# Queries and keys of both layers kept in fp32, with scores computed by one fp32 matmul per head instead of three fp16 products

A Trainium2 kernel in raw Bass, reviewed for correctness before it was run.

## The reference

~~~python
import numpy as np
import jax
import jax.numpy as jnp
def _softmax(x, axis=-1):
    return jax.nn.softmax(x, axis=axis)
def _gelu(x):
    return jax.nn.gelu(x, approximate=True)
def _silu(x):
    return jax.nn.silu(x)
def _sigmoid(x):
    return jax.nn.sigmoid(x)
def _layernorm(x, axis=-1, eps=1e-5):
    m = jnp.mean(x, axis=axis, keepdims=True)
    v = jnp.var(x, axis=axis, keepdims=True)
    return (x - m) / jnp.sqrt(v + eps)
def _scatter_add(tgt, idx, src, axis=0):
    return tgt.at[idx].add(src)
def _segment_sum(src, seg, n):
    return jax.ops.segment_sum(src, seg, n)
kernel_name = 'mk_adj_seq_d2_adj_256_de14f3'
def setup_inputs(seed: int = 0):
    np.random.seed(seed)
    _w = jnp.asarray
    def _rec_inputs():
        import jax
        import jax.numpy as jnp
        _gk = jax.random.key(seed)
        x = -0.0005207 + 1.001 * jax.random.normal(jax.random.fold_in(_gk, 1), (128, 128, 256), jnp.float32)
        _a = jax.random.bernoulli(jax.random.fold_in(_gk, 2), 0.0625, (128, 128, 128))
        adj = _a.astype(jnp.int32)
        return x, adj
    x, adj = _rec_inputs()
    def _L0_gnn_setup():
        import jax, jax.numpy as jnp
        import numpy as np
        B, N, D = (8, 1024, 256)
        H = 8
        DH = D // H
        R = 4
        FF = 1024
        EPS = 1e-05
        def _lin(k, fan_in, shape):
            return jax.random.normal(k, shape, jnp.float32) * (1.0 / np.sqrt(fan_in))
        def _ln(x, g, b):
            m = x.mean(-1, keepdims=True)
            v = ((x - m) ** 2).mean(-1, keepdims=True)
            return (x - m) * jax.lax.rsqrt(v + EPS) * g + b
        key = jax.random.key(seed)
        ks = jax.random.split(key, 16)
        src = jax.random.normal(ks[0], (B, N, D), jnp.float32)
        adj_matrix = jax.random.randint(ks[1], (B, N, N), 0, 5, dtype=jnp.int32)
        Wq = _lin(ks[2], D, (D, D))
        bq = jnp.zeros((D,), jnp.float32)
        Wk = _lin(ks[3], D, (D, D))
        bk = jnp.zeros((D,), jnp.float32)
        Wv = _lin(ks[4], D, (R, D, D))
        bv = jnp.zeros((R, D), jnp.float32)
        Wo = _lin(ks[5], D, (D, D))
        bo = jnp.zeros((D,), jnp.float32)
        W1 = _lin(ks[6], D, (D, FF))
        b1 = jnp.zeros((FF,), jnp.float32)
        W2 = _lin(ks[7], FF, (FF, D))
        b2 = jnp.zeros((D,), jnp.float32)
        g1 = jnp.ones((D,), jnp.float32)
        beta1 = jnp.zeros((D,), jnp.float32)
        g2 = jnp.ones((D,), jnp.float32)
        beta2 = jnp.zeros((D,), jnp.float32)
        return dict(src=src, adj_matrix=adj_matrix, Wq=Wq, bq=bq, Wk=Wk, bk=bk, Wv=Wv, bv=bv, Wo=Wo, bo=bo, W1=W1, b1=b1, W2=W2, b2=b2, g1=g1, beta1=beta1, g2=g2, beta2=beta2)
    _L0_gnn_all = _L0_gnn_setup()
    _L0_gnn_in = {k: v for k, v in _L0_gnn_all.items() if k in ('Wq', 'bq', 'Wk', 'bk', 'Wv', 'bv', 'Wo', 'bo', 'W1', 'b1', 'W2', 'b2', 'g1', 'beta1', 'g2', 'beta2', )}
    del _L0_gnn_all
    def _L1_gnn_setup():
        import jax, jax.numpy as jnp
        import numpy as np
        ALPHA = 0.2
        EPS = 1e-05
        NEG = -9000000000000000.0
        H, DH = (8, 32)
        def _layernorm(x, g, b):
            mu = jnp.mean(x, axis=-1, keepdims=True)
            var = jnp.mean(jnp.square(x - mu), axis=-1, keepdims=True)
            return (x - mu) * jax.lax.rsqrt(var + EPS) * g + b
        key = jax.random.key(seed)
        ks = jax.random.split(key, 6)
        w, n, d = (4, 2048, 256)
        feats = jax.random.normal(ks[0], (w, n, d), dtype=jnp.float32)
        adj = jax.random.randint(ks[1], (w, n, n), 0, 2, dtype=jnp.int32)
        adj = adj.at[:, jnp.arange(n), jnp.arange(n)].set(1)
        s = 0.06
        Wq = jax.random.normal(ks[2], (d, H * DH), dtype=jnp.float32) * s
        Wk = jax.random.normal(ks[3], (d, H * DH), dtype=jnp.float32) * s
        Wv = jax.random.normal(ks[4], (d, H * DH), dtype=jnp.float32) * s
        Wffn = jax.random.normal(ks[5], (H * DH, H * DH + d), dtype=jnp.float32) * 0.05
        g1 = jnp.ones((H * DH,), jnp.float32)
        b1 = jnp.zeros((H * DH,), jnp.float32)
        g2 = jnp.ones((H * DH,), jnp.float32)
        b2 = jnp.zeros((H * DH,), jnp.float32)
        return {'features': feats, 'adj': adj, 'Wq': Wq, 'Wk': Wk, 'Wv': Wv, 'Wffn': Wffn, 'g1': g1, 'b1': b1, 'g2': g2, 'b2': b2}
    _L1_gnn_all = _L1_gnn_setup()
    _L1_gnn_in = {k: v for k, v in _L1_gnn_all.items() if k in ('Wq', 'Wk', 'Wv', 'Wffn', 'g1', 'b1', 'g2', 'b2', )}
    del _L1_gnn_all
    return {
        "x": x,
        "adj": adj,
        "L0_gnn_Wq": _L0_gnn_in["Wq"],
        "L0_gnn_bq": _L0_gnn_in["bq"],
        "L0_gnn_Wk": _L0_gnn_in["Wk"],
        "L0_gnn_bk": _L0_gnn_in["bk"],
        "L0_gnn_Wv": _L0_gnn_in["Wv"],
        "L0_gnn_bv": _L0_gnn_in["bv"],
        "L0_gnn_Wo": _L0_gnn_in["Wo"],
        "L0_gnn_bo": _L0_gnn_in["bo"],
        "L0_gnn_W1": _L0_gnn_in["W1"],
        "L0_gnn_b1": _L0_gnn_in["b1"],
        "L0_gnn_W2": _L0_gnn_in["W2"],
        "L0_gnn_b2": _L0_gnn_in["b2"],
        "L0_gnn_g1": _L0_gnn_in["g1"],
        "L0_gnn_beta1": _L0_gnn_in["beta1"],
        "L0_gnn_g2": _L0_gnn_in["g2"],
        "L0_gnn_beta2": _L0_gnn_in["beta2"],
        "L1_gnn_Wq": _L1_gnn_in["Wq"],
        "L1_gnn_Wk": _L1_gnn_in["Wk"],
        "L1_gnn_Wv": _L1_gnn_in["Wv"],
        "L1_gnn_Wffn": _L1_gnn_in["Wffn"],
        "L1_gnn_g1": _L1_gnn_in["g1"],
        "L1_gnn_b1": _L1_gnn_in["b1"],
        "L1_gnn_g2": _L1_gnn_in["g2"],
        "L1_gnn_b2": _L1_gnn_in["b2"],
    }
def reference(x, adj, L0_gnn_Wq, L0_gnn_bq, L0_gnn_Wk, L0_gnn_bk, L0_gnn_Wv, L0_gnn_bv, L0_gnn_Wo, L0_gnn_bo, L0_gnn_W1, L0_gnn_b1, L0_gnn_W2, L0_gnn_b2, L0_gnn_g1, L0_gnn_beta1, L0_gnn_g2, L0_gnn_beta2, L1_gnn_Wq, L1_gnn_Wk, L1_gnn_Wv, L1_gnn_Wffn, L1_gnn_g1, L1_gnn_b1, L1_gnn_g2, L1_gnn_b2):
    import jax
    import jax.numpy as jnp
    def _L0_gnn_ref(src, adj_matrix, Wq, bq, Wk, bk, Wv, bv, Wo, bo, W1, b1, W2, b2, g1, beta1, g2, beta2):
        import jax, jax.numpy as jnp
        import numpy as np
        B, N, D = (8, 1024, 256)
        H = 8
        DH = D // H
        R = 4
        FF = 1024
        EPS = 1e-05
        def _lin(k, fan_in, shape):
            return jax.random.normal(k, shape, jnp.float32) * (1.0 / np.sqrt(fan_in))
        def _ln(x, g, b):
            m = x.mean(-1, keepdims=True)
            v = ((x - m) ** 2).mean(-1, keepdims=True)
            return (x - m) * jax.lax.rsqrt(v + EPS) * g + b
        Bb, Nn, Dm = src.shape
        h, dh = (H, Dm // H)
        q = (src @ Wq + bq).reshape(Bb, Nn, h, dh).transpose(0, 2, 1, 3)
        k = (src @ Wk + bk).reshape(Bb, Nn, h, dh).transpose(0, 2, 1, 3)
        scores = jnp.einsum('bhid,bhjd->bhij', q, k) / np.sqrt(dh)
        attn = jax.nn.softmax(scores, axis=-1)
        out = jnp.zeros_like(q)
        for r in range(Wv.shape[0]):
            v_r = (src @ Wv[r] + bv[r]).reshape(Bb, Nn, h, dh).transpose(0, 2, 1, 3)
            mask = (adj_matrix == r)[:, None]
            out = out + jnp.einsum('bhij,bhjd->bhid', attn * mask, v_r)
        attn_out = out.transpose(0, 2, 1, 3).reshape(Bb, Nn, Dm) @ Wo + bo
        x = _ln(src + attn_out, g1, beta1)
        ff = jax.nn.gelu(x @ W1 + b1, approximate=False) @ W2 + b2
        return _ln(x + ff, g2, beta2)
    def _L1_gnn_ref(features, adj, Wq, Wk, Wv, Wffn, g1, b1, g2, b2):
        import jax, jax.numpy as jnp
        import numpy as np
        ALPHA = 0.2
        EPS = 1e-05
        NEG = -9000000000000000.0
        H, DH = (8, 32)
        def _layernorm(x, g, b):
            mu = jnp.mean(x, axis=-1, keepdims=True)
            var = jnp.mean(jnp.square(x - mu), axis=-1, keepdims=True)
            return (x - mu) * jax.lax.rsqrt(var + EPS) * g + b
        w, n, d = features.shape
        def heads(x):
            return x.reshape(w, n, H, DH).transpose(0, 2, 1, 3)
        q = heads(features @ Wq)
        k = heads(features @ Wk)
        v = heads(features @ Wv)
        e = jnp.einsum('whqd,whkd->whqk', q, k)
        e = jnp.where(e >= 0, e, ALPHA * e)
        attn = jax.nn.softmax(jnp.where(adj[:, None] > 0, e, NEG), axis=-1)
        h = jnp.einsum('whqk,whkd->whqd', attn, v)
        h = h.transpose(0, 2, 1, 3).reshape(w, n, H * DH)
        out = _layernorm(h, g1, b1)
        out = jnp.concatenate([out, features], axis=-1) @ Wffn.T
        out = _layernorm(out, g2, b2)
        return out + features
    x = _L0_gnn_ref(x, adj, L0_gnn_Wq, L0_gnn_bq, L0_gnn_Wk, L0_gnn_bk, L0_gnn_Wv, L0_gnn_bv, L0_gnn_Wo, L0_gnn_bo, L0_gnn_W1, L0_gnn_b1, L0_gnn_W2, L0_gnn_b2, L0_gnn_g1, L0_gnn_beta1, L0_gnn_g2, L0_gnn_beta2)
    x = _L1_gnn_ref(x, adj, L1_gnn_Wq, L1_gnn_Wk, L1_gnn_Wv, L1_gnn_Wffn, L1_gnn_g1, L1_gnn_b1, L1_gnn_g2, L1_gnn_b2)
    return x
_drawn_inputs = setup_inputs
def setup_inputs(seed=0):
    import zlib
    import numpy as np
    out = dict(_drawn_inputs(seed))
    spreads = {'L0_gnn_bq': (0.0, 0.376),
     'L0_gnn_bk': (0.0, 0.8),
     'L0_gnn_bv': (0.0, 0.1),
     'L0_gnn_bo': (0.0, 0.1),
     'L0_gnn_b1': (0.0, 0.1),
     'L0_gnn_b2': (0.0, 0.1),
     'L0_gnn_g1': (1.0, 0.2),
     'L0_gnn_beta1': (0.0, 0.1),
     'L0_gnn_g2': (1.0, 0.2),
     'L0_gnn_beta2': (0.0, 0.1),
     'L1_gnn_g1': (1.0, 0.2),
     'L1_gnn_b1': (0.0, 0.1),
     'L1_gnn_g2': (1.0, 0.2),
     'L1_gnn_b2': (0.0, 0.1)}
    factors = {}
    for name, (base, spread) in spreads.items():
        noise = np.random.default_rng([zlib.crc32(name.encode()), seed]).standard_normal(out[name].shape)
        drawn = base * np.exp(spread * noise) if base else spread * noise
        out[name] = jnp.asarray(drawn.astype(out[name].dtype))
    for name, factor in factors.items():
        out[name] = (out[name] * factor).astype(out[name].dtype)
    return out
~~~

## The kernel before

This version passed the check below.

Parts that the change does not touch are left out, as marked.

~~~python
from contextlib import ExitStack
import concourse.bass as bass
from concourse import mybir
F32 = mybir.dt.float32
F16 = mybir.dt.float16
I32 = mybir.dt.int32
ALU = mybir.AluOpType
ACT = mybir.ActivationFunctionType
AX_X = mybir.AxisListType.X
P = 128
G = 2
T = G * P
HEADS = 8
DH = 32
ROWS = P // DH
REL = 4
EPS = 1e-5
ALPHA = 0.2
NEG = -9e15
BANK = 512
BANKS = 8
CONSTANTS = 8
PE_BANKS = [
    ("xT0", 7, 0, "xT0_lo", 1, 1),
    ("adjT", 0, 0, "adjT_sb", 1, 1),
    ("h_0", 2, 2, "h_gelu", 4, 1),
    ("h_1", 4, 2, "h_gelu", 4, 2),
    ("oT1", 5, 4, "oT1_affine", 1, 1),
    ("h_2", 7, 2, "h_gelu", 4, 3),
    ("h_3", 2, 2, "h_gelu", 4, 4),
    ("q0", 6, 0, "q0_lo", 1, 1),
    ("s1_0", 1, 3, "s1_masked", 4, 1),
    ("s1_1", 5, 3, "s1_masked", 4, 2),
    ("s1_2", 0, 3, "s1_masked", 4, 3),
    ("s1_3", 4, 3, "s1_masked", 4, 4),
    ("o0_0", 7, 1, "o0_added", 2, 1),
    ("o0_1", 1, 1, "o0_added", 2, 2),
    ("k0", 5, 0, "k0_lo", 1, 1),
    ("w", 0, 4, "w_normed", 1, 1),
    ("f", 2, 2, "f_added", 1, 1),
    ("oT0", 4, 1, "oT0_lo", 1, 1),
    ("pT1_0", 7, 3, "pT1_lo", 4, 1),
    ("pT1_1", 5, 3, "pT1_lo", 4, 2),
    ("v0_0", 3, 0, "v0_lo", 4, 1),
    ("y0", 1, 1, "y0_added", 1, 1),
    ("pT1_2", 4, 3, "pT1_lo", 4, 3),
    ("pT1_3", 2, 3, "pT1_lo", 4, 4),
    ("s0_0", 7, 0, "p0_exp", 4, 1),
    ("s0_1", 0, 0, "p0_exp", 4, 2),
    ("s0_2", 5, 0, "p0_exp", 4, 3),
    ("s0_3", 6, 0, "p0_exp", 4, 4),
    ("xT1", 4, 2, "xT1_lo", 1, 1),
    ("v0_1", 2, 0, "v0_lo", 4, 2),
    ("v0_2", 1, 0, "v0_lo", 4, 3),
    ("v0_3", 7, 0, "v0_lo", 4, 4),
    ("o1_0", 4, 3, "o1_scaled", 2, 1),
    ("o1_1", 0, 3, "o1_scaled", 2, 2),
    ("q1", 3, 2, "q1_lo", 1, 1),
    ("yT0", 0, 1, "yT0_lo", 1, 1),
    ("pT0_0", 2, 0, "pT0_lo", 4, 1),
    ("pT0_1", 4, 0, "pT0_lo", 4, 2),
    ("pT0_2", 1, 0, "pT0_lo", 4, 3),
    ("pT0_3", 5, 0, "pT0_lo", 4, 4),
    ("k1", 6, 2, "k1_lo", 1, 1),
    ("v1", 3, 2, "v1_lo", 1, 1),
]
SEMAPHORES = {
    "pe": ["xT0_ps", "adjT_ps", "s1_ps", "h_ps", "o0_ps", "w_ps", "q0_ps", "k0_ps", "oT0_ps", "pT1_ps",
           "f_ps", "s0_ps", "v0_ps", "y0_ps", "xT1_ps", "o1_ps", "q1_ps", "k1_ps", "v1_ps", "yT0_ps",
           "pT0_ps", "oT1_ps"],
    "act": ["xT0_hi", "adjT_sb", "q0_hi", "k0_hi", "v0_hi", "p0_exp", "pT0_hi", "o0_half", "oT0_hi", "yT0_hi",
            "h_gelu", "h_hi", "xT1_hi", "q1_hi", "k1_hi", "v1_hi", "p1_exp", "pT1_hi", "oT1_affine", "oT1_hi",
            "w_normed"],
    "dve": ["xT0_lo", "q0_lo", "k0_lo", "v0_lo", "p0_max", "pT0_lo", "p0_masked", "o0_recip", "o0_added",
            "oT0_lo", "y0_added", "y0_stats", "y0_mean", "y0_normed", "yT0_lo",
            "f_added", "f_stats", "f_mean", "f_normed", "xT1_lo", "q1_lo", "k1_lo", "v1_lo",
            "adj1_mask", "s1_masked", "s1_leaky", "p1_max", "pT1_lo", "o1_recip", "o1_scaled", "o1_stats",
            "o1_mean", "o1_normed", "w_stats", "w_mean"],
    "pool": ["adj0_f", "adj0_masks", "p0_masked_too", "o0_scaled", "x_plus_bo", "y0_eps", "y0_rstd", "x1_scaled", "x1_ready",
             "x1_plus_b2", "h_lo", "f_eps", "f_rstd", "x2_scaled", "x2_ready", "o1_eps", "o1_rstd", "oT1_lo",
             "w_eps", "w_rstd", "w_product", "w_shift", "x2_plus_b", "out_scaled", "out_ready"],
    "dma": ["x_in_0", "x_in_1", "adj0_in", "adj1_in", "out_stored"],
}
def build(nc, a, out):
    x_d, adj_d = a["x"], a["adj"]
    B, N, D = x_d.shape
    FF = a["L0_gnn_W1"].shape[1]
    PAIRS = B // G
    KC = D // P
    FC = FF // P
    C = HEADS // ROWS
    V = REL * D
    SCALE = 1.0 / float(DH) ** 0.5
    assert N == P and D == HEADS * DH and B % (2 * G) == 0 and KC == C == 2
    with ExitStack() as ctx:
        def sb(name, shape, dt=F32):
            return ctx.enter_context(nc.sbuf_tensor(name, [P] + shape, dt))
        bank = [ctx.enter_context(nc.psum_tensor(f"bank{i}", [P, BANK], F32)) for i in range(BANKS)]
# ... lines 99 to 110 left out
        minus_half, minus_one = (sb(n, [G]) for n in ("minus_half", "minus_one"))
        x_sb = [sb(f"x_sb{u}", [G, D]) for u in range(2)]
        xbo = [sb(f"xbo{u}", [G, D]) for u in range(2)]
        adj0_i = sb("adj0_i", [G, P], I32)
        adj0_f = sb("adj0_f", [G, P])
        adjT = sb("adjT", [G, P])
        rel_mask = sb("rel_mask", [G, REL, P], F16)
        adj1_i = sb("adj1_i", [G, P], I32)
        neg_mask = sb("neg_mask", [G, P])
        xT0, q0, k0, oT0, yT0, q1, k1, oT1 = (
            sb(n, [2, KC, T], F16) for n in ("xT0", "q0", "k0", "oT0", "yT0", "q1", "k1", "oT1"))
        xT1 = [sb(f"xT1_{u}", [2, KC, T], F16) for u in range(2)]
        v0 = sb("v0", [G, REL * HEADS, 2, DH], F16)
        p0 = sb("p0", [ROWS, G, C, P])
        p0_nmax = sb("p0_nmax", [ROWS, G, C])
        p0_sum, p0_rsum = (sb(n, [G, C, ROWS]) for n in ("p0_sum", "p0_rsum"))
        pT0 = [sb(f"pT0_{g}", [2, HEADS, P], F16) for g in range(G)]
        pm0 = [sb(f"pm0_{g}", [2, REL, HEADS, P], F16) for g in range(G)]
        o0 = sb("o0", [G, D])
        o0_lo = sb("o0_lo", [G, D])
# ... lines 131 to 150 left out
        s_vectors = ctx.enter_context(nc.semaphore("vectors_landed"))
        s_const = ctx.enter_context(nc.semaphore("constants_set"))
        s_scaled = ctx.enter_context(nc.semaphore("weights_scaled"))
        s_hi = ctx.enter_context(nc.semaphore("weights_hi"))
        s_lo = ctx.enter_context(nc.semaphore("weights_lo"))
        s_ffnT = ctx.enter_context(nc.semaphore("wffn_transposed"))
        s_apart = ctx.enter_context(nc.semaphore("waits_apart"))
# ... lines 158 to 160 left out
        staged = {}
        def place(name, buf, at, chunks, cols):
            staged[name] = buf[:, at:at + chunks * cols].rearrange("p (k n) -> p k n", k=chunks)
            return at + chunks * cols
# ... lines 165 to 180 left out
        with nc.Block() as block:
# ... lines 182 to 192 left out
            landed_w = {n: ctx.enter_context(nc.semaphore(n + "_landed")) for n in staged}
# ... lines 194 to 265 left out
        S = {name: ctx.enter_context(nc.semaphore(name)) for names in SEMAPHORES.values() for name in names}
# ... lines 267 to 310 left out
        with nc.Block() as block:
# ... lines 312 to 340 left out
            def _(pe):
# ... lines 342 to 346 left out
                def project_T(o, w, xT, c):
                    return products(o, [([w[:, s, k, c * P:(c + 1) * P] for s in range(2)],
                                         [xT[:, s, k] for s in range(2)]) for k in range(KC)])
                def rows_of(w, xT, g, cols, at=0):
                    return [([xT[:, s, k, g * P:(g + 1) * P] for s in range(2)], [w[:, s, at + k, cols] for s in range(2)])
                            for k in range(w.shape[2] // (2 if w is wffn else 1))]
# ... lines 353 to 358 left out
                def transpose_x(m, u, n):
                    if bank_read("xT0", n):
                        pe.wait_ge(*bank_read("xT0", n))
                    pe.wait_ge(S[f"x_in_{u}"], landed(m, u))
                    transpose_rows(ps("xT0"), x_sb[u]).then_inc(S["xT0_ps"], 1)
                def transpose_adj(m, n):
                    if bank_read("adjT", n):
# ... lines 366 to 370 left out
                def queries_keys_0(m, n, job, w):
                    if bank_read(job, n):
                        pe.wait_ge(*bank_read(job, n))
                    pe.wait_ge(S["xT0_lo"], m + 1)
                    for c in range(KC):
                        last = project_T(ps(job)[:, c * T:(c + 1) * T], w, xT0, c)
                    last.then_inc(S[job + "_ps"], 1)
                def values_0(m, n, i):
                    g, cols = i // 2, slice(i % 2 * BANK, (i % 2 + 1) * BANK)
                    if bank_read(f"v0_{i}", n):
                        pe.wait_ge(*bank_read(f"v0_{i}", n))
                    nc.tensor.matmul(ps(f"v0_{i}")[:], ones16[:], bv_rows[:, cols], start=True, stop=False)
                    products(ps(f"v0_{i}")[:], rows_of(wv0, xT0, g, cols), first=False).then_inc(S["v0_ps"], 1)
                def scores(layer, q, k, m, n):
                    found = filter(None, (bank_before(f"s{layer}_{r}", n) for r in range(ROWS)))
                    for name, (per, ahead) in dict(sorted((name, (per, ahead)) for name, per, ahead in found)).items():
                        if name not in (f"q{layer}_lo", f"k{layer}_lo"):
                            pe.wait_ge(S[name], per * n + ahead)
                    pe.wait_ge(S[f"q{layer}_lo"], m + 1)
                    pe.wait_ge(S[f"k{layer}_lo"], m + 1)
                    for g in range(G):
                        for c in range(C):
                            at = (g * C + c) * P
                            for j, (s, t) in enumerate(((0, 0), (0, 1), (1, 0))):
                                for r in range(ROWS):
                                    rows = slice(r * DH, (r + 1) * DH)
                                    last = nc.tensor.matmul(
                                        ps(f"s{layer}_{r}")[:, at:at + P], q[rows, s, c, g * P:(g + 1) * P],
                                        k[rows, t, c, g * P:(g + 1) * P], start=(j == 0), stop=(j == 2),
                                        tile_position=(r * DH, 0))
                    last.then_inc(S[f"s{layer}_ps"], 1)
                def transpose_probs(layer, p, m, n, g):
                    pe.wait_ge(S[f"p{layer}_exp"], 4 * m + 4)
                    for c in range(C):
                        i = g * C + c
                        if bank_read(f"pT{layer}_{i}", n):
                            pe.wait_ge(*bank_read(f"pT{layer}_{i}", n))
                        for r in range(ROWS):
                            last = nc.tensor.transpose(ps(f"pT{layer}_{i}")[:, r * P:(r + 1) * P], p[:, r, g, c], ident[:])
                        last.then_inc(S[f"pT{layer}_ps"], 1)
                def attend_0(m, n, g):
                    if bank_read(f"o0_{g}", n):
                        pe.wait_ge(*bank_read(f"o0_{g}", n))
                    pe.wait_ge(S["p0_masked"], 12 * m + 6 * g + 6)
                    pe.wait_ge(S["p0_masked_too"], 4 * m + 2 * g + 2)
                    pe.wait_ge(S["v0_lo"], 4 * m + 2 * g + 2)
                    for hd in range(HEADS):
                        o = ps(f"o0_{g}")[:, hd * 2 * DH:(hd + 1) * 2 * DH]
# ... lines 419 to 425 left out
                def transpose_attention_0(m, n):
                    if bank_read("oT0", n):
                        pe.wait_ge(*bank_read("oT0", n))
                    pe.wait_ge(S["o0_scaled"], m + 1)
                    transpose_rows(ps("oT0"), o0).then_inc(S["oT0_ps"], 1)
                def output_projection(m, n):
                    if bank_read("y0", n):
# ... lines 433 to 437 left out
                def transpose_x1(m, n):
                    if bank_read("yT0", n):
                        pe.wait_ge(*bank_read("yT0", n))
                    pe.wait_ge(S["x1_ready"], m + 1)
                    transpose_rows(ps("yT0"), x1).then_inc(S["yT0_ps"], 1)
                def hidden(m, n, i):
                    if bank_read(f"h_{i}", n):
# ... lines 445 to 555 left out
            def _(act):
                copy = ACT.Copy
                def x_high(m):
                    act.wait_ge(S["xT0_ps"], m + 1)
                    if past(m):
                        act.wait_ge(S["v0_ps"], 4 * m)
                    nc.scalar.activation(flat(xT0[:, 0]), ps("xT0")[:], copy).then_inc(S["xT0_hi"], 1)
                def adj_out(m):
                    act.wait_ge(S["adjT_ps"], m + 1)
                    if past(m):
                        act.wait_ge(S["adj0_masks"], m)
                    nc.scalar.activation(flat(adjT[:]), ps("adjT")[:, 0:T], copy).then_inc(S["adjT_sb"], 1)
                def gelu(m, i):
                    act.wait_ge(S["h_ps"], 4 * m + i + 1)
                    if past(m):
                        act.wait_ge(S["h_lo"], 4 * m + i - 3)
                    for c in (2 * i, 2 * i + 1):
                        last = nc.scalar.activation(h_f[:, c], ps(f"h_{i}")[:, (c % 2) * T:(c % 2 + 1) * T],
                                                    ACT.Gelu, bias=bff_col[:, c:c + 1])
                    last.then_inc(S["h_gelu"], 1)
                def hidden_high(m, i):
                    if past(m):
                        act.wait_ge(S["f_ps"], m)
                    act.wait_ge(S["h_gelu"], 4 * m + i + 1)
                    nc.scalar.activation(h[:, 0, 2 * i:2 * i + 2], h_f[:, 2 * i:2 * i + 2], copy).then_inc(S["h_hi"], 1)
                def exp_1(m, r):
                    act.wait_ge(S["p1_max"], 4 * m + r + 1)
                    for g in range(G):
                        for c in range(C):
                            last = nc.scalar.activation(p1[:, r, g, c], p1[:, r, g, c], ACT.Exp,
                                                        bias=p1_nmax[:, r, g, c:c + 1])
                    last.then_inc(S["p1_exp"], 1)
                def exp_0(m, r):
                    if past(m):
                        act.wait_ge(S["pT0_ps"], 4 * m)
                        act.wait_ge(S["o0_recip"], m)
                    act.wait_ge(S["p0_max"], 4 * m + r + 1)
                    for g in range(G):
                        for c in range(C):
                            at = (g * C + c) * P
                            last = nc.scalar.activation(p0[:, r, g, c], ps(f"s0_{r}")[:, at:at + P], ACT.Exp,
                                                        bias=p0_nmax[:, r, g, c:c + 1], accum_out=p0_sum[:, g, c, r:r + 1])
                    last.then_inc(S["p0_exp"], 1)
                def queries_keys_high_0(m, name, tile, col):
                    act.wait_ge(S[name + "_ps"], m + 1)
                    if past(m):
                        act.wait_ge(S["s0_ps"], m)
                    for c in range(KC):
                        last = nc.scalar.activation(tile[:, 0, c], ps(name)[:, c * T:(c + 1) * T], ACT.Identity,
                                                    bias=col[:, c:c + 1])
                    last.then_inc(S[name + "_hi"], 1)
                def attention_half_0(m, g):
                    act.wait_ge(S["o0_ps"], 2 * m + g + 1)
                    if past(m):
                        act.wait_ge(S["o0_added"], 2 * m + g - 1)
                    nc.scalar.activation(by_head(o0_lo[:, g]), halves_0(g)[:, :, 1], copy).then_inc(S["o0_half"], 1)
                def attention_high_0(m):
                    act.wait_ge(S["oT0_ps"], m + 1)
                    if past(m):
                        act.wait_ge(S["y0_ps"], m)
                    nc.scalar.activation(flat(oT0[:, 0]), ps("oT0")[:], copy).then_inc(S["oT0_hi"], 1)
                def probs_high_1(m, g):
                    for c in range(C):
                        i = g * C + c
                        act.wait_ge(S["pT1_ps"], 4 * m + i + 1)
                        if past(m):
                            act.wait_ge(S["o1_ps"], 2 * m + g - 1)
                        nc.scalar.activation(flat(pT1[:, 0, g, head_cols(c)]), ps(f"pT1_{i}")[:], copy).then_inc(S["pT1_hi"], 1)
                def values_high_0(m, i):
                    act.wait_ge(S["v0_ps"], 4 * m + i + 1)
                    if past(m):
                        act.wait_ge(S["o0_ps"], 2 * m + i // 2 - 1)
                    nc.scalar.activation(value_part(i, 0), by_head(ps(f"v0_{i}")), copy).then_inc(S["v0_hi"], 1)
                def x2_high(m, u):
                    act.wait_ge(S["xT1_ps"], m + 1)
                    if past(m - 1):
                        act.wait_ge(S["w_ps"], m - 1)
                        act.wait_ge(S["v1_ps"], m - 1)
                    nc.scalar.activation(flat(xT1[u][:, 0]), ps("xT1")[:], copy).then_inc(S["xT1_hi"], 1)
                def queries_keys_high_1(m, name, tile):
                    act.wait_ge(S[name + "_ps"], m + 1)
                    if past(m):
                        act.wait_ge(S["s1_ps"], m)
                    nc.scalar.activation(flat(tile[:, 0]), ps(name)[:], copy).then_inc(S[name + "_hi"], 1)
                def values_high_1(m):
                    act.wait_ge(S["v1_ps"], m + 1)
                    if past(m):
                        act.wait_ge(S["o1_ps"], 2 * m)
                    for g in range(G):
                        last = nc.scalar.activation(v1[:, 0, g, :, 0:DH],
                                                    ps("v1")[:, g * D:(g + 1) * D].rearrange("p (h d) -> p h d", d=DH), copy)
                    last.then_inc(S["v1_hi"], 1)
                def x1_high(m):
                    act.wait_ge(S["yT0_ps"], m + 1)
                    if past(m):
                        act.wait_ge(S["h_ps"], 4 * m)
                    nc.scalar.activation(flat(yT0[:, 0]), ps("yT0")[:], copy).then_inc(S["yT0_hi"], 1)
                def probs_high_0(m, g):
                    for c in range(C):
                        i = g * C + c
                        act.wait_ge(S["pT0_ps"], 4 * m + i + 1)
                        if past(m):
                            act.wait_ge(S["p0_masked"], 12 * m + 6 * g - 6)
                        nc.scalar.activation(flat(pT0[g][:, 0, head_cols(c)]), ps(f"pT0_{i}")[:], copy).then_inc(S["pT0_hi"], 1)
                def last_rows_normed(m):
                    act.wait_ge(S["w_shift"], m + 1)
# ... lines 662 to 667 left out
                def attention_affine_1(m):
# ... lines 669 to 671 left out
                    for c in range(KC):
                        last = nc.scalar.activation(oT1_f[:, c], ps("oT1")[:, c * T:(c + 1) * T], ACT.Identity,
                                                    scale=g1_col[:, c:c + 1], bias=b1_col[:, c:c + 1])
                    last.then_inc(S["oT1_affine"], 1)
                def attention_high_1(m):
                    act.wait_ge(S["oT1_affine"], m + 1)
                    if past(m):
                        act.wait_ge(S["w_ps"], m)
                    nc.scalar.activation(oT1[:, 0], oT1_f[:], copy).then_inc(S["oT1_hi"], 1)
                def steps(n, u):
                    if live(n):
# ... lines 683 to 689 left out
                    if live(n - 2):
                        hidden_high(n - 2, 0)
                        gelu(n - 2, 2)
                        gelu(n - 2, 3)
                    if live(n - 4):
                        attention_high_1(n - 4)
                    if live(n - 2):
                        hidden_high(n - 2, 1)
                    if live(n):
                        queries_keys_high_0(n, "q0", q0, bq_col)
                    if live(n - 1):
                        attention_half_0(n - 1, 0)
                    if live(n - 2):
                        hidden_high(n - 2, 2)
                        hidden_high(n - 2, 3)
                    if live(n - 1):
                        attention_half_0(n - 1, 1)
                    if live(n - 3):
                        exp_1(n - 3, 0)
                        exp_1(n - 3, 1)
                        exp_1(n - 3, 2)
                    if live(n):
                        queries_keys_high_0(n, "k0", k0, bk_col)
                    if live(n - 3):
                        exp_1(n - 3, 3)
                    if live(n - 1):
                        attention_high_0(n - 1)
                    if live(n - 3):
                        probs_high_1(n - 3, 0)
                    if live(n - 4):
                        last_rows_normed(n - 4)
                    if live(n):
# ... lines 722 to 726 left out
                    if live(n):
                        exp_0(n, 0)
                        values_high_0(n, 1)
                        exp_0(n, 1)
                        values_high_0(n, 2)
                        exp_0(n, 2)
                        exp_0(n, 3)
                        values_high_0(n, 3)
                    if live(n - 2):
                        queries_keys_high_1(n - 2, "q1", q1)
                    if live(n):
                        probs_high_0(n, 0)
                    if live(n - 1):
                        x1_high(n - 1)
                    if live(n):
                        probs_high_0(n, 1)
                    if live(n - 2):
                        values_high_1(n - 2)
                        queries_keys_high_1(n - 2, "k1", k1)
                pipeline(act, steps, 0, 4)
            @block.vector
            def _(dve):
                V_ = nc.vector
                def low(to, source, high):
                    return V_.tensor_tensor(to, source, high, ALU.subtract)
                def x_low(m):
                    dve.wait_ge(S["xT0_hi"], m + 1)
                    low(flat(xT0[:, 1]), ps("xT0")[:], flat(xT0[:, 0])).then_inc(S["xT0_lo"], 1)
                def queries_keys_low_0(m, name, tile, col):
                    dve.wait_ge(S[name + "_hi"], m + 1)
                    for c in range(KC):
                        last = V_.scalar_tensor_tensor(tile[:, 1, c], ps(name)[:, c * T:(c + 1) * T], col[:, c:c + 1],
                                                       tile[:, 0, c], ALU.add, ALU.subtract)
                    last.then_inc(S[name + "_lo"], 1)
                def no_edge(m):
                    dve.wait_ge(S["adj1_in"], 16 * m + 16)
                    if past(m):
                        dve.wait_ge(S["s1_masked"], 4 * m)
                    V_.tensor_scalar(neg_mask[:], adj1_i[:], 0.0, NEG / ALPHA, ALU.is_le, ALU.mult).then_inc(S["adj1_mask"], 1)
                def mask_scores_1(m, r):
                    V_.tensor_tensor(p1[:, r], ps(f"s1_{r}")[:].rearrange("p (g c j) -> p g c j", g=G, c=C),
                                     neg_mask[:].unsqueeze(2).broadcast_to([P, G, C, P]), ALU.add).then_inc(S["s1_masked"], 1)
                def leaky_1(m, r):
                    p = p1[:, r].rearrange("p g c j -> p (g c j)")
                    dve.wait_ge(S["s1_masked"], 4 * m + r + 1)
                    V_.scalar_tensor_tensor(p, p, ALPHA, p, ALU.mult, ALU.max).then_inc(S["s1_leaky"], 1)
                def max_1(m, r):
                    dve.wait_ge(S["s1_leaky"], 4 * m + r + 1)
                    V_.tensor_reduce(flat(p1_nmax[:, r]), p1[:, r].rearrange("p g c j -> p (g c) j"),
                                     AX_X, ALU.max, negate=True).then_inc(S["p1_max"], 1)
                def scores_out_1(m):
                    dve.wait_ge(S["s1_ps"], m + 1)
# ... lines 779 to 788 left out
                def max_0(m):
                    dve.wait_ge(S["s0_ps"], m + 1)
                    if past(m):
                        dve.wait_ge(S["p0_exp"], 4 * m)
                    for r in range(ROWS):
                        V_.tensor_reduce(flat(p0_nmax[:, r]),
                                         ps(f"s0_{r}")[:].rearrange("p (g j) -> p g j", j=P), AX_X, ALU.max,
                                         negate=True).then_inc(S["p0_max"], 1)
                def probs_low_0(m, g):
                    for c in range(C):
                        i = g * C + c
                        if c == 0 and past(m):
                            dve.wait_ge(S["p0_masked_too"], 4 * m + 2 * g - 2)
                        dve.wait_ge(S["pT0_hi"], 4 * m + i + 1)
                        low(flat(pT0[g][:, 1, head_cols(c)]), ps(f"pT0_{i}")[:], flat(pT0[g][:, 0, head_cols(c)])).then_inc(S["pT0_lo"], 1)
                def probs_low_1(m, g):
# ... lines 805 to 830 left out
                def attention_added_0(m, g):
                    if g == 0 and past(m):
                        dve.wait_ge(S["oT0_ps"], m)
                    dve.wait_ge(S["o0_half"], 2 * m + g + 1)
                    V_.tensor_tensor(by_head(o0[:, g]), halves_0(g)[:, :, 0], by_head(o0_lo[:, g]), ALU.add).then_inc(S["o0_added"], 1)
                def attention_low_0(m):
                    dve.wait_ge(S["oT0_hi"], m + 1)
                    low(flat(oT0[:, 1]), ps("oT0")[:], flat(oT0[:, 0])).then_inc(S["oT0_lo"], 1)
                def statistics(name, rows, m):
                    st, mv, _, _ = ln[name]
                    if past(m):
                        dve.wait_ge(S[name + "_normed"], m if name == "w" else 2 * m)
                    for g in range(G):
                        V_.bn_stats(st[:, g], rows(g)).then_inc(S[name + "_stats"], 1)
                    for g in range(G):
                        dve.wait_ge(S[name + "_stats"], 2 * m + g + 1)
                        dve.sem_inc(s_apart)
                        V_.bn_aggr(mv[:, g], st[:, g]).then_inc(S[name + "_mean"], 1)
                def normalize(name, rows, to, m):
                    _, mv, _, rs = ln[name]
                    dve.wait_ge(S[name + "_rstd"], m + 1)
# ... lines 852 to 854 left out
                def residual_0(m, u):
                    dve.wait_ge(S["y0_ps"], m + 1)
                    dve.wait_ge(S["x_plus_bo"], m + 1)
                    if past(m):
                        dve.wait_ge(S["x1_scaled"], m)
                    V_.tensor_tensor(flat(y0[:]), ps("y0")[:], flat(xbo[u][:]), ALU.add).then_inc(S["y0_added"], 1)
                    dve.wait_ge(S["y0_added"], m + 1)
                    statistics("y0", lambda g: y0[:, g], m)
                def x1_low(m):
                    dve.wait_ge(S["yT0_hi"], m + 1)
                    low(flat(yT0[:, 1]), ps("yT0")[:], flat(yT0[:, 0])).then_inc(S["yT0_lo"], 1)
                def residual_ff(m):
                    dve.wait_ge(S["f_ps"], m + 1)
                    dve.wait_ge(S["x1_plus_b2"], m + 1)
                    if past(m):
                        dve.wait_ge(S["x2_scaled"], m)
                    V_.tensor_tensor(flat(f[:]), ps("f")[:], flat(x1b[:]), ALU.add).then_inc(S["f_added"], 1)
                    dve.wait_ge(S["f_added"], m + 1)
                    statistics("f", lambda g: f[:, g], m)
                def x2_low(m, u):
                    dve.wait_ge(S["xT1_hi"], m + 1)
                    low(flat(xT1[u][:, 1]), ps("xT1")[:], flat(xT1[u][:, 0])).then_inc(S["xT1_lo"], 1)
                def queries_keys_low_1(m, name, tile):
                    dve.wait_ge(S[name + "_hi"], m + 1)
                    low(flat(tile[:, 1]), ps(name)[:], flat(tile[:, 0])).then_inc(S[name + "_lo"], 1)
                def attention_scaled_1(m):
                    def rows(g):
                        return ps(f"o1_{g}")[:, 0:HEADS * (DH + 1)].rearrange("p (h d) -> p h d", d=DH + 1)
                    for g in range(G):
                        dve.wait_ge(S["o1_ps"], 2 * m + g + 1)
                        V_.reciprocal(o1_rsum[:, g].unsqueeze(2), rows(g)[:, :, DH:DH + 1]).then_inc(S["o1_recip"], 1)
                    if past(m):
                        dve.wait_ge(S["oT1_ps"], m)
                    for g in range(G):
                        dve.wait_ge(S["o1_recip"], 2 * m + g + 1)
                        V_.tensor_tensor(o1[:, g].rearrange("p (h d) -> p h d", d=DH), rows(g)[:, :, 0:DH],
                                         o1_rsum[:, g].unsqueeze(2).broadcast_to([P, HEADS, DH]), ALU.mult).then_inc(S["o1_scaled"], 1)
                    dve.wait_ge(S["o1_scaled"], 2 * m + 2)
                    statistics("o1", lambda g: o1[:, g], m)
# ... lines 894 to 896 left out
                def steps(n, u):
# ... lines 898 to 900 left out
                        by_edge_type(n - 1, 0)
                        by_edge_type(n - 1, 1)
                        recip_0(n - 1)
                    if live(n - 3):
                        scores_out_1(n - 3)
                    if live(n - 1):
                        attention_added_0(n - 1, 0)
                    if live(n - 4):
                        last_rows(n - 4)
                    if live(n):
                        queries_keys_low_0(n, "q0", q0, bq_col)
                    if live(n - 1):
                        attention_added_0(n - 1, 1)
                    if live(n):
                        queries_keys_low_0(n, "k0", k0, bk_col)
                    if live(n - 2):
                        residual_ff(n - 2)
                    if live(n - 1):
                        attention_low_0(n - 1)
                    if live(n - 3):
                        probs_low_1(n - 3, 0)
                    if live(n - 2):
                        normalize("f", lambda g: f[:, g], lambda g: f[:, g], n - 2)
                    if live(n - 1):
# ... lines 925 to 934 left out
                        normalize("y0", lambda g: y0[:, g], lambda g: y0[:, g], n - 1)
                    if live(n):
                        values_low_0(n, 0)
                        values_low_0(n, 1)
                        values_low_0(n, 2)
                    if live(n - 3):
                        attention_scaled_1(n - 3)
                    if live(n):
                        values_low_0(n, 3)
                    if live(n - 2):
                        queries_keys_low_1(n - 2, "q1", q1)
                    if live(n):
                        probs_low_0(n, 0)
                    if live(n - 3):
                        normalize("o1", lambda g: o1[:, g], lambda g: o1[:, g], n - 3)
                    if live(n - 1):
                        x1_low(n - 1)
                    if live(n):
                        probs_low_0(n, 1)
                    if live(n - 2):
                        values_low_1(n - 2)
                        queries_keys_low_1(n - 2, "k1", k1)
                pipeline(dve, steps, 0, 4)
            @block.gpsimd
            def _(pool):
                V_ = nc.gpsimd
                def both(r):
                    return r[:].unsqueeze(1).broadcast_to([P, G, D])
                def adj_floats(m):
                    pool.wait_ge(S["adj0_in"], 16 * m + 16)
                    if past(m):
# ... lines 966 to 968 left out
                def edge_types(m):
                    pool.wait_ge(S["adjT_sb"], m + 1)
                    if past(m):
                        pool.wait_ge(S["p0_masked"], 12 * m)
                        pool.wait_ge(S["p0_masked_too"], 4 * m)
                    pool.sem_inc(s_apart)
# ... lines 975 to 977 left out
                def by_edge_type(m, g):
                    pool.wait_ge(S["pT0_lo"], 4 * m + 2 * g + 2)
                    pool.wait_ge(S["adj0_masks"], m + 1)
                    if past(m):
# ... lines 982 to 985 left out
                def attention_scaled_0(m):
                    pool.wait_ge(S["o0_recip"], m + 1)
                    pool.wait_ge(S["o0_added"], 2 * m + 2)
                    heads = o0[:].rearrange("p g (h d) -> p (g h) d", d=DH)
                    V_.tensor_tensor(heads, heads, p0_rsum[:].rearrange("p g c r -> p (g c r)").unsqueeze(2).broadcast_to(
                        [P, G * HEADS, DH]), ALU.mult).then_inc(S["o0_scaled"], 1)
                def residual_bias_0(m, u):
                    pool.wait_ge(S[f"x_in_{u}"], landed(m, u))
                    if past(m - 1):
                        pool.wait_ge(S["y0_added"], m - 1)
                    V_.tensor_tensor(xbo[u][:], x_sb[u][:], both(bo_row), ALU.add).then_inc(S["x_plus_bo"], 1)
                def rstd(name, m):
                    _, mv, ve, rs = ln[name]
# ... lines 999 to 1089 left out
_INS = ["x", "adj", "L0_gnn_Wq", "L0_gnn_bq", "L0_gnn_Wk", "L0_gnn_bk", "L0_gnn_Wv", "L0_gnn_bv", "L0_gnn_Wo", "L0_gnn_bo",
        "L0_gnn_W1", "L0_gnn_b1", "L0_gnn_W2", "L0_gnn_b2", "L0_gnn_g1", "L0_gnn_beta1", "L0_gnn_g2", "L0_gnn_beta2",
        "L1_gnn_Wq", "L1_gnn_Wk", "L1_gnn_Wv", "L1_gnn_Wffn", "L1_gnn_g1", "L1_gnn_b1", "L1_gnn_g2", "L1_gnn_b2"]
def kernel(**inputs):
# ... lines 1094 to 1099 left out
    for name in _INS:
        a = _np.ascontiguousarray(inputs[name])
        arrays[f"in_{name}_dram"] = a
        args[name] = nc.dram_tensor(f"in_{name}_dram", a.shape, _mybir.dt.from_np(a.dtype), kind="ExternalInput").ap()
    x = inputs["x"]
    out = nc.dram_tensor("out_dram", x.shape, _mybir.dt.float32, kind="ExternalOutput").ap()
# ... lines 1106 to 1109 left out
~~~

## The change

The queries and keys of both attention layers used to be split into fp16 high and low halves, one written by ScalarE and the other by VectorE, and the scores summed three fp16 products. Here ScalarE copies each projection out of PSUM once, as fp32, adding the bias in layer 0. TensorE multiplies those tiles directly, one matmul per head. VectorE loses four steps per trip, and the semaphores `q0_sb`, `k0_sb`, `q1_sb` and `k1_sb` both hand the tiles to TensorE and free the projection banks.

~~~diff
--- before.py
+++ after.py
@@ -27,16 +27,16 @@
     ("h_1", 4, 2, "h_gelu", 4, 2),
     ("oT1", 5, 4, "oT1_affine", 1, 1),
     ("h_2", 7, 2, "h_gelu", 4, 3),
     ("h_3", 2, 2, "h_gelu", 4, 4),
-    ("q0", 6, 0, "q0_lo", 1, 1),
+    ("q0", 6, 0, "q0_sb", 1, 1),
     ("s1_0", 1, 3, "s1_masked", 4, 1),
     ("s1_1", 5, 3, "s1_masked", 4, 2),
     ("s1_2", 0, 3, "s1_masked", 4, 3),
     ("s1_3", 4, 3, "s1_masked", 4, 4),
     ("o0_0", 7, 1, "o0_added", 2, 1),
     ("o0_1", 1, 1, "o0_added", 2, 2),
-    ("k0", 5, 0, "k0_lo", 1, 1),
+    ("k0", 5, 0, "k0_sb", 1, 1),
     ("w", 0, 4, "w_normed", 1, 1),
     ("f", 2, 2, "f_added", 1, 1),
     ("oT0", 4, 1, "oT0_lo", 1, 1),
     ("pT1_0", 7, 3, "pT1_lo", 4, 1),
@@ -54,27 +54,27 @@
     ("v0_2", 1, 0, "v0_lo", 4, 3),
     ("v0_3", 7, 0, "v0_lo", 4, 4),
     ("o1_0", 4, 3, "o1_scaled", 2, 1),
     ("o1_1", 0, 3, "o1_scaled", 2, 2),
-    ("q1", 3, 2, "q1_lo", 1, 1),
+    ("q1", 3, 2, "q1_sb", 1, 1),
     ("yT0", 0, 1, "yT0_lo", 1, 1),
     ("pT0_0", 2, 0, "pT0_lo", 4, 1),
     ("pT0_1", 4, 0, "pT0_lo", 4, 2),
     ("pT0_2", 1, 0, "pT0_lo", 4, 3),
     ("pT0_3", 5, 0, "pT0_lo", 4, 4),
-    ("k1", 6, 2, "k1_lo", 1, 1),
+    ("k1", 6, 2, "k1_sb", 1, 1),
     ("v1", 3, 2, "v1_lo", 1, 1),
 ]
 SEMAPHORES = {
     "pe": ["xT0_ps", "adjT_ps", "s1_ps", "h_ps", "o0_ps", "w_ps", "q0_ps", "k0_ps", "oT0_ps", "pT1_ps",
            "f_ps", "s0_ps", "v0_ps", "y0_ps", "xT1_ps", "o1_ps", "q1_ps", "k1_ps", "v1_ps", "yT0_ps",
            "pT0_ps", "oT1_ps"],
-    "act": ["xT0_hi", "adjT_sb", "q0_hi", "k0_hi", "v0_hi", "p0_exp", "pT0_hi", "o0_half", "oT0_hi", "yT0_hi",
-            "h_gelu", "h_hi", "xT1_hi", "q1_hi", "k1_hi", "v1_hi", "p1_exp", "pT1_hi", "oT1_affine", "oT1_hi",
+    "act": ["xT0_hi", "adjT_sb", "q0_sb", "k0_sb", "v0_hi", "p0_exp", "pT0_hi", "o0_half", "oT0_hi", "yT0_hi",
+            "h_gelu", "h_hi", "xT1_hi", "q1_sb", "k1_sb", "v1_hi", "p1_exp", "pT1_hi", "oT1_affine", "oT1_hi",
             "w_normed"],
-    "dve": ["xT0_lo", "q0_lo", "k0_lo", "v0_lo", "p0_max", "pT0_lo", "p0_masked", "o0_recip", "o0_added",
+    "dve": ["xT0_lo", "v0_lo", "p0_max", "pT0_lo", "p0_masked", "o0_recip", "o0_added",
             "oT0_lo", "y0_added", "y0_stats", "y0_mean", "y0_normed", "yT0_lo",
-            "f_added", "f_stats", "f_mean", "f_normed", "xT1_lo", "q1_lo", "k1_lo", "v1_lo",
+            "f_added", "f_stats", "f_mean", "f_normed", "xT1_lo", "v1_lo",
             "adj1_mask", "s1_masked", "s1_leaky", "p1_max", "pT1_lo", "o1_recip", "o1_scaled", "o1_stats",
             "o1_mean", "o1_normed", "w_stats", "w_mean"],
     "pool": ["adj0_f", "adj0_masks", "p0_masked_too", "o0_scaled", "x_plus_bo", "y0_eps", "y0_rstd", "x1_scaled", "x1_ready",
              "x1_plus_b2", "h_lo", "f_eps", "f_rstd", "x2_scaled", "x2_ready", "o1_eps", "o1_rstd", "oT1_lo",
@@ -116,10 +116,10 @@
         adjT = sb("adjT", [G, P])
         rel_mask = sb("rel_mask", [G, REL, P], F16)
         adj1_i = sb("adj1_i", [G, P], I32)
         neg_mask = sb("neg_mask", [G, P])
-        xT0, q0, k0, oT0, yT0, q1, k1, oT1 = (
-            sb(n, [2, KC, T], F16) for n in ("xT0", "q0", "k0", "oT0", "yT0", "q1", "k1", "oT1"))
+        xT0, oT0, yT0, oT1 = (sb(n, [2, KC, T], F16) for n in ("xT0", "oT0", "yT0", "oT1"))
+        q0, k0, q1, k1 = (sb(n, [KC, T]) for n in ("q0", "k0", "q1", "k1"))
         xT1 = [sb(f"xT1_{u}", [2, KC, T], F16) for u in range(2)]
         v0 = sb("v0", [G, REL * HEADS, 2, DH], F16)
         p0 = sb("p0", [ROWS, G, C, P])
         p0_nmax = sb("p0_nmax", [ROWS, G, C])
@@ -383,22 +383,20 @@
                     products(ps(f"v0_{i}")[:], rows_of(wv0, xT0, g, cols), first=False).then_inc(S["v0_ps"], 1)
                 def scores(layer, q, k, m, n):
                     found = filter(None, (bank_before(f"s{layer}_{r}", n) for r in range(ROWS)))
                     for name, (per, ahead) in dict(sorted((name, (per, ahead)) for name, per, ahead in found)).items():
-                        if name not in (f"q{layer}_lo", f"k{layer}_lo"):
+                        if name not in (f"q{layer}_sb", f"k{layer}_sb"):
                             pe.wait_ge(S[name], per * n + ahead)
-                    pe.wait_ge(S[f"q{layer}_lo"], m + 1)
-                    pe.wait_ge(S[f"k{layer}_lo"], m + 1)
+                    pe.wait_ge(S[f"q{layer}_sb"], m + 1)
+                    pe.wait_ge(S[f"k{layer}_sb"], m + 1)
                     for g in range(G):
                         for c in range(C):
                             at = (g * C + c) * P
-                            for j, (s, t) in enumerate(((0, 0), (0, 1), (1, 0))):
-                                for r in range(ROWS):
-                                    rows = slice(r * DH, (r + 1) * DH)
-                                    last = nc.tensor.matmul(
-                                        ps(f"s{layer}_{r}")[:, at:at + P], q[rows, s, c, g * P:(g + 1) * P],
-                                        k[rows, t, c, g * P:(g + 1) * P], start=(j == 0), stop=(j == 2),
-                                        tile_position=(r * DH, 0))
+                            for r in range(ROWS):
+                                rows = slice(r * DH, (r + 1) * DH)
+                                last = nc.tensor.matmul(
+                                    ps(f"s{layer}_{r}")[:, at:at + P], q[rows, c, g * P:(g + 1) * P],
+                                    k[rows, c, g * P:(g + 1) * P], start=True, stop=True, tile_position=(r * DH, 0))
                     last.then_inc(S[f"s{layer}_ps"], 1)
                 def transpose_probs(layer, p, m, n, g):
                     pe.wait_ge(S[f"p{layer}_exp"], 4 * m + 4)
                     for c in range(C):
@@ -595,16 +593,16 @@
                             at = (g * C + c) * P
                             last = nc.scalar.activation(p0[:, r, g, c], ps(f"s0_{r}")[:, at:at + P], ACT.Exp,
                                                         bias=p0_nmax[:, r, g, c:c + 1], accum_out=p0_sum[:, g, c, r:r + 1])
                     last.then_inc(S["p0_exp"], 1)
-                def queries_keys_high_0(m, name, tile, col):
+                def queries_keys_out_0(m, name, tile, col):
                     act.wait_ge(S[name + "_ps"], m + 1)
                     if past(m):
                         act.wait_ge(S["s0_ps"], m)
                     for c in range(KC):
-                        last = nc.scalar.activation(tile[:, 0, c], ps(name)[:, c * T:(c + 1) * T], ACT.Identity,
+                        last = nc.scalar.activation(tile[:, c], ps(name)[:, c * T:(c + 1) * T], ACT.Identity,
                                                     bias=col[:, c:c + 1])
-                    last.then_inc(S[name + "_hi"], 1)
+                    last.then_inc(S[name + "_sb"], 1)
                 def attention_half_0(m, g):
                     act.wait_ge(S["o0_ps"], 2 * m + g + 1)
                     if past(m):
                         act.wait_ge(S["o0_added"], 2 * m + g - 1)
@@ -631,13 +629,13 @@
                     if past(m - 1):
                         act.wait_ge(S["w_ps"], m - 1)
                         act.wait_ge(S["v1_ps"], m - 1)
                     nc.scalar.activation(flat(xT1[u][:, 0]), ps("xT1")[:], copy).then_inc(S["xT1_hi"], 1)
-                def queries_keys_high_1(m, name, tile):
+                def queries_keys_out_1(m, name, tile):
                     act.wait_ge(S[name + "_ps"], m + 1)
                     if past(m):
                         act.wait_ge(S["s1_ps"], m)
-                    nc.scalar.activation(flat(tile[:, 0]), ps(name)[:], copy).then_inc(S[name + "_hi"], 1)
+                    nc.scalar.activation(flat(tile[:]), ps(name)[:], copy).then_inc(S[name + "_sb"], 1)
                 def values_high_1(m):
                     act.wait_ge(S["v1_ps"], m + 1)
                     if past(m):
                         act.wait_ge(S["o1_ps"], 2 * m)
@@ -695,9 +693,9 @@
                         attention_high_1(n - 4)
                     if live(n - 2):
                         hidden_high(n - 2, 1)
                     if live(n):
-                        queries_keys_high_0(n, "q0", q0, bq_col)
+                        queries_keys_out_0(n, "q0", q0, bq_col)
                     if live(n - 1):
                         attention_half_0(n - 1, 0)
                     if live(n - 2):
                         hidden_high(n - 2, 2)
@@ -708,9 +706,9 @@
                         exp_1(n - 3, 0)
                         exp_1(n - 3, 1)
                         exp_1(n - 3, 2)
                     if live(n):
-                        queries_keys_high_0(n, "k0", k0, bk_col)
+                        queries_keys_out_0(n, "k0", k0, bk_col)
                     if live(n - 3):
                         exp_1(n - 3, 3)
                     if live(n - 1):
                         attention_high_0(n - 1)
@@ -732,18 +730,18 @@
                         exp_0(n, 2)
                         exp_0(n, 3)
                         values_high_0(n, 3)
                     if live(n - 2):
-                        queries_keys_high_1(n - 2, "q1", q1)
+                        queries_keys_out_1(n - 2, "q1", q1)
                     if live(n):
                         probs_high_0(n, 0)
                     if live(n - 1):
                         x1_high(n - 1)
                     if live(n):
                         probs_high_0(n, 1)
                     if live(n - 2):
                         values_high_1(n - 2)
-                        queries_keys_high_1(n - 2, "k1", k1)
+                        queries_keys_out_1(n - 2, "k1", k1)
                 pipeline(act, steps, 0, 4)
             @block.vector
             def _(dve):
                 V_ = nc.vector
@@ -751,14 +749,8 @@
                     return V_.tensor_tensor(to, source, high, ALU.subtract)
                 def x_low(m):
                     dve.wait_ge(S["xT0_hi"], m + 1)
                     low(flat(xT0[:, 1]), ps("xT0")[:], flat(xT0[:, 0])).then_inc(S["xT0_lo"], 1)
-                def queries_keys_low_0(m, name, tile, col):
-                    dve.wait_ge(S[name + "_hi"], m + 1)
-                    for c in range(KC):
-                        last = V_.scalar_tensor_tensor(tile[:, 1, c], ps(name)[:, c * T:(c + 1) * T], col[:, c:c + 1],
-                                                       tile[:, 0, c], ALU.add, ALU.subtract)
-                    last.then_inc(S[name + "_lo"], 1)
                 def no_edge(m):
                     dve.wait_ge(S["adj1_in"], 16 * m + 16)
                     if past(m):
                         dve.wait_ge(S["s1_masked"], 4 * m)
@@ -873,11 +865,8 @@
                     statistics("f", lambda g: f[:, g], m)
                 def x2_low(m, u):
                     dve.wait_ge(S["xT1_hi"], m + 1)
                     low(flat(xT1[u][:, 1]), ps("xT1")[:], flat(xT1[u][:, 0])).then_inc(S["xT1_lo"], 1)
-                def queries_keys_low_1(m, name, tile):
-                    dve.wait_ge(S[name + "_hi"], m + 1)
-                    low(flat(tile[:, 1]), ps(name)[:], flat(tile[:, 0])).then_inc(S[name + "_lo"], 1)
                 def attention_scaled_1(m):
                     def rows(g):
                         return ps(f"o1_{g}")[:, 0:HEADS * (DH + 1)].rearrange("p (h d) -> p h d", d=DH + 1)
                     for g in range(G):
@@ -906,14 +895,10 @@
                     if live(n - 1):
                         attention_added_0(n - 1, 0)
                     if live(n - 4):
                         last_rows(n - 4)
-                    if live(n):
-                        queries_keys_low_0(n, "q0", q0, bq_col)
                     if live(n - 1):
                         attention_added_0(n - 1, 1)
-                    if live(n):
-                        queries_keys_low_0(n, "k0", k0, bk_col)
                     if live(n - 2):
                         residual_ff(n - 2)
                     if live(n - 1):
                         attention_low_0(n - 1)
@@ -940,10 +925,8 @@
                     if live(n - 3):
                         attention_scaled_1(n - 3)
                     if live(n):
                         values_low_0(n, 3)
-                    if live(n - 2):
-                        queries_keys_low_1(n - 2, "q1", q1)
                     if live(n):
                         probs_low_0(n, 0)
                     if live(n - 3):
                         normalize("o1", lambda g: o1[:, g], lambda g: o1[:, g], n - 3)
@@ -952,9 +935,8 @@
                     if live(n):
                         probs_low_0(n, 1)
                     if live(n - 2):
                         values_low_1(n - 2)
-                        queries_keys_low_1(n - 2, "k1", k1)
                 pipeline(dve, steps, 0, 4)
             @block.gpsimd
             def _(pool):
                 V_ = nc.gpsimd
~~~

## The check

The check is the build for the chip, then a run in the instruction-level simulator with its race detector on. The run must end, and the outputs must be finite and agree with the reference within bounds. The ways it can end:

A. it passes
B. a data race: two accesses to the same memory (SBUF, PSUM or DRAM) that nothing orders, a PSUM bank conflict among them
C. a semaphore race: a wait that different increments can meet, or an increment or clear that is not ordered with a wait and can change what the wait sees
D. deadlock or hang: instructions wait on each other for ever, whether the build finds the cycle, the simulator stops, or the run times out
E. NaN or inf turns up in an output or on the way
F. wrong values: finite, but they differ from the reference by more than the check allows
G. a read of memory that was never written or still holds another tile's data, or an access out of bounds
H. the build refuses the kernel: no space, an operand or instruction that the hardware rules do not allow, or a check of the builder such as low-precision accumulation
I. the chip stops the program with an error

## The review, before the run

**Lost VectorE order (least trusted).** TensorE used to wait on `q*_lo` and `k*_lo`, so it inherited everything VectorE had done before them. VectorE waited on `q*_hi` and inherited ScalarE's progress. Both orders are gone, so any access that leaned on them would now race.

- `v1` on TensorE: `values_low_1` came before the `k1` low step, so `k1_lo` implied `v1_lo`. `attend_1` is not shown. It must still need `pT1_lo` for trip m, which VectorE raises a step after `v1_lo` for m. The order survives either way.
- `p1` and `p1_nmax` overwritten by VectorE: `dve.wait_ge(S["s1_ps"], m + 1)` suffices. In TensorE's order the scores of m follow the `pT1` transposes of m-1, which waited for `p1_exp`.
- `pT0[g][:, 1]` overwritten by VectorE while Pool may still read it: `attend_0(m-1)` waits on `p0_masked_too` before TensorE runs the `pT0` transposes of m. ScalarE waits on those through `pT0_ps`, and VectorE waits on ScalarE through `pT0_hi`.
- `p0_rsum` overwritten while Pool reads it: `attention_low_0` of the earlier trip waited for `oT0_hi`, which follows `oT0_ps` and `o0_scaled`.
- `v0`, `oT0`, `yT0`, `xT1` and `pT1` low halves each wait on their own `_hi`. ScalarE's matching step waits for the last TensorE reader.

No path needs the removed edges.

**New tiles.** ScalarE is the only writer and TensorE the only reader.
- Read after write: `pe.wait_ge(S[f"q{layer}_sb"], m + 1)` and the same for `k`. The increment sits on the last activation, so both `c` halves are covered.
- Write after read: `act.wait_ge(S["s0_ps"], m)` for layer 0 and `s1_ps` for layer 1. Each fires on the last score matmul of m-1.

**Banks.**
- Bank 6 runs q0, s0_3, k1.
- Bank 5 runs k0, then pT1_1.
- Bank 3 runs q1, then v1.

VectorE no longer reads a projection bank, so ScalarE's `_sb` is the true last read. Counts stay at one per trip, matching `1, 1` in `PE_BANKS`. `scores` skips the `_sb` name in its bank loop but waits for it two lines later with the same m + 1. The `s1` banks follow pT0_2, oT1, adjT and h_1, which are untouched.

**Row tiles.** Head row r always writes `s{layer}_{r}`, so four row tiles use four banks. The Trainium skill's PSUM page makes collisions between row tiles a matter of sharing a bank, and within one `scores` call none is shared. Every matmul has `start=True, stop=True`. No partial sum remains open for a later start to clear, and finished columns keep their data.

**Deadlock.** `_sb` sits where `_hi` sat in ScalarE's unchanged order. The removed VectorE waits can only relax the graph.

**Semaphores.** Eight names become four, each raised by one engine and waited at rising values. No shown line still uses an old name.

**Shapes and space.** `[KC, T]` fp32 is 2048 bytes per partition, the same as `[2, KC, T]` fp16. `flat(tile[:])` gives 512 columns, matching `ps(name)[:]`. `q[rows, c, g * P:(g + 1) * P]` is 32 × 128 and so is `k`, giving a 128 × 128 output. Head c·4 + r is indexed as before.

**Numerics.** The dropped low × low term is now included, so scores should be at least as exact. The layer 0 bias enters once, through `ACT.Identity`.

**Build.** This is the first fp32 non-transpose matmul in the shown code, and it uses `tile_position=(r * DH, 0)`. The tile row equals the operands' start partition, as the skill's TensorE page requires. Nothing there excludes fp32 from row tiles. fp32 transposes already follow waits in this kernel. A builder rule against fp32 row tiles is the main remaining doubt.

Chances: A 84, B 4, C 1, D 1, E 1, F 2, G 1, H 5, I 1.

Forecast: A

## The result

The version passed the check. It also gave the right result on a Trainium2 chip.

## Why

The change removes VectorE from the path between the query and key projections and the scores. It holds because each order VectorE supplied there is now supplied by ScalarE directly, still stands through another wait, or was never needed.

**Tiles `q0`, `k0`, `q1`, `k1`.** ScalarE writes them and TensorE reads them. `pe.wait_ge(S[f"q{layer}_sb"], m + 1)` and its `k` twin order the read after the write. In layer 0 two activations fill the tile and `last.then_inc(S[name + "_sb"], 1)` sits on the second. Had it sat on the first, TensorE could have read the `c = 1` half too early. The next overwrite waits for `S["s0_ps"]` or `S["s1_ps"]` at m, raised by the last score matmul of the previous trip.

**Projection banks.** The `PE_BANKS` rows for q0, k0, q1 and k1 now name `_sb`. That is right only because no VectorE step reads the projections out of those banks any more. Both definitions (`queries_keys_low_0`, `queries_keys_low_1`) and their four calls went together. If the `k0` or `q1` low step had stayed while its row named `_sb`, TensorE could have refilled the bank under VectorE's read. On bank 6, s0_3 follows q0; `scores` skips `q0_sb` in its bank loop but waits for it just after, at m + 1. On bank 5, pT1_1 waits for `k0_sb`; on bank 3, v1 waits for `q1_sb`.

**Inherited order.** TensorE no longer learns VectorE's progress through `q*_lo` and `k*_lo`. The shown consumers carry their own waits: `attend_0` waits on `p0_masked`, `p0_masked_too` and `v0_lo`. `attend_1` is in left-out lines. The pass with the race detector on shows that the removed waits were not the only order for any access in that run.

**Accumulation.** Each score block is one matmul with `start=True, stop=True`. A later start in the same bank finds no open sum. Had the surviving matmul kept the flags of the second or third product, which do not start, it would have added onto earlier contents wherever the written-bits were set. The four row tiles write four different banks, `s{layer}_{r}`, so they do not meet in one.

**Layout and size.** `[KC, T]` in fp32 takes 2 × 256 × 4 = 2048 bytes per partition, exactly what `[2, KC, T]` took in fp16. `q[rows, c, g * P:(g + 1) * P]` is 32 by 128, and its start partition `r * DH` equals the tile row in `tile_position=(r * DH, 0)`. The build accepted fp32 operands in row tiles, which no shown line had used before.

**Numbers.** The three fp16 products left out low × low. One fp32 product has no such term to leave out. The layer 0 bias enters once, in `bias=col[:, c:c + 1]`; the deleted VectorE step had re-added it only to form the low half.

**Not settled.** The output error, the margin to the bound and the running time are not shown. The slips named above were not run. The order of TensorE's steps is read from `PE_BANKS` and not from the step list, which is left out.

## On a chip

Nothing shown says whether the simulator would catch row tiles running side by side that collide in a PSUM bank, or whether the chip's fp32 products round as the simulator's do. The first rests on the four separate banks in the code and on the Trainium skill's page on PSUM, which has row tiles sharing a bank and quadrant raise an error or give wrong sums; the second rests on nothing shown. Here the chip gave the right result.

## The review in hindsight

The forecast was right. The deciding step was "VectorE no longer reads a projection bank, so ScalarE's `_sb` is the true last read", together with the search for accesses that had leaned on the lost `_lo` waits. That search covered, among others, `v1`, `p1`, `pT0` and `p0_rsum` and named another order for each.

One link was assumed: "It must still need `pT1_lo` for trip m" speaks of `attend_1`, whose lines are left out. The result agrees with it but does not print that wait. The doubt about the build, fp32 operands in row tiles, was reasonably named and kept at 5; the build accepted them.

## What to carry to other kernels

When a change takes an engine out of a chain, check two things: that the new release signal comes from the true last reader of each buffer and bank, and that no other access relied on order inherited through the removed wait. Confirm that every step of the removed engine on those buffers went with it. When several matmuls become one, check the start flag of the survivor, and that concurrent row tiles still write separate PSUM banks.
